# A change to a kernel

A Trainium2 kernel in raw Bass for eight cores. Each change is traced through the code before it is run; then its result is given, and at the end why.

## The inputs

From the reference program:

~~~python
kernel_name = 'mk_sandwich_d1_jaxref_1024_826f98'
def setup_inputs(seed: int = 0):
    np.random.seed(seed)
    _w = jnp.asarray
    def _L0_attn_setup():
        import math
        import jax, jax.numpy as jnp
        import numpy as np
        N_HEAD = 16
        STEP_DIM = 4
        def _make_mask(T):
            m = jnp.tril(jnp.ones((T, T), dtype=jnp.float32))
            cols = jnp.arange(T)
            keep_col = cols % STEP_DIM != STEP_DIM - 1
            return m * keep_col[None, :].astype(jnp.float32)
        key = jax.random.key(seed)
        ks = jax.random.split(key, 9)
        B, T, C = (2, 2048, 1024)
        s = 1.0 / math.sqrt(C)
        return {'x': jax.random.normal(ks[0], (B, T, C), dtype=jnp.float32), 'Wq': jax.random.normal(ks[1], (C, C), dtype=jnp.float32) * s, 'bq': jnp.zeros((C,), dtype=jnp.float32), 'Wk': jax.random.normal(ks[2], (C, C), dtype=jnp.float32) * s, 'bk': jnp.zeros((C,), dtype=jnp.float32), 'Wv': jax.random.normal(ks[3], (C, C), dtype=jnp.float32) * s, 'bv': jnp.zeros((C,), dtype=jnp.float32), 'Wp': jax.random.normal(ks[4], (C, C), dtype=jnp.float32) * s, 'bp': jnp.zeros((C,), dtype=jnp.float32)}
    _L0_attn_in = _L0_attn_setup()
    def _L0_ffn_setup():
        import jax, jax.numpy as jnp
        import numpy as np
        NUM_OPS, B, T, D = (8, 8, 512, 1024)
        key = jax.random.key(seed)
        k1, k2, k3, k4 = jax.random.split(key, 4)
        x = jax.random.normal(k1, (B, T, D), dtype=jnp.float32)
        W = jax.random.normal(k2, (NUM_OPS, D, D), dtype=jnp.float32) * 0.02
        b = jnp.zeros((NUM_OPS, D), dtype=jnp.float32)
        logits = 0.001 * jax.random.normal(k3, (NUM_OPS,), dtype=jnp.float32)
        u = jax.random.uniform(k4, (NUM_OPS,), dtype=jnp.float32, minval=1e-06, maxval=1.0 - 1e-06)
        return {'x': x, 'W': W, 'b': b, 'logits': logits, 'u': u}
    _L0_ffn_in = _L0_ffn_setup()
    _d = {
        "L0_attn_x": _L0_attn_in["x"],
        "L0_attn_Wq": _L0_attn_in["Wq"],
        "L0_attn_bq": _L0_attn_in["bq"],
        "L0_attn_Wk": _L0_attn_in["Wk"],
        "L0_attn_bk": _L0_attn_in["bk"],
        "L0_attn_Wv": _L0_attn_in["Wv"],
        "L0_attn_bv": _L0_attn_in["bv"],
        "L0_attn_Wp": _L0_attn_in["Wp"],
        "L0_attn_bp": _L0_attn_in["bp"],
        "L0_ffn_W": _L0_ffn_in["W"],
        "L0_ffn_b": _L0_ffn_in["b"],
        "L0_ffn_logits": _L0_ffn_in["logits"],
        "L0_ffn_u": _L0_ffn_in["u"],
    }
    _x0 = _d["L0_attn_x"]
    _d["L0_attn_x"] = jax.random.normal(jax.random.fold_in(jax.random.key(seed), 1), (4, 4096, 1024), dtype=_x0.dtype)
    del _x0
    return _d
~~~

## The kernel

This version passes the check below. Parts that the changes do not touch are left out, as marked.

~~~python
import numpy as np
import ml_dtypes
import concourse.bass as bass
import concourse.mybir as mybir
from concourse.bass_utils import run_bass_kernel_spmd
from concourse.bass_core_rust import IndirectOffsetOnAxis
F32 = mybir.dt.float32
BF16 = mybir.dt.bfloat16
I32 = mybir.dt.int32
AF = mybir.ActivationFunctionType
ALU = mybir.AluOpType
AX = mybir.AxisListType
B, T, C, H, D = 4, 4096, 1024, 16, 64
KT = 3072
TQ = 2048
NT = 4
EPS = 1e-5
SBUF_LOW = 2176
SBUF_HIGH = 229368
LOG8 = float(np.log(8.0))
BAND = 86
N0 = [0, 84, 170, 256, 340, 426]
DIAG = [[0], [1], [2, 5], [3, 4]]
def host_masks(r):
    m = np.zeros((128, 6, BAND), dtype=np.float32)
    for j in range(6):
        key = 128 * j + np.arange(128)
        pos = 4 * (key // 3) + key % 3
        query = 2 * (N0[j] + np.arange(BAND)) + r
        m[:, j, :] = pos[:, None] <= query[None, :]
    return np.ascontiguousarray(m.reshape(128, 6 * BAND))
def steps_of(t):
    full = [[(c, 0, 512, 0)] for c in range(6 * t)]
    diag = []
    for js in DIAG:
        off, parts = 0, []
        for j in js:
            parts.append((6 * t + j, N0[j], 512 - N0[j], off))
            off += 512 - N0[j]
        diag.append(parts)
    return full + diag
STEPS = []
FIRST, LAST = [], []
# ... lines 44 to 48 left out
NP = len(STEPS) // 2
BASE = [FIRST[8 * t] for t in range(NT)]
COUNT = [LAST[8 * t + 7] + 1 - FIRST[8 * t] for t in range(NT)]
TAIL = [12, 13, 14, 15]
def masked(s):
    k, parts = STEPS[s]
    return parts[0][0] >= 6 * (k // 8)
def unit_us(u):
    return {"K": 1.32, "Q": 1.73, "V": 1.73, "N": 0.4, "C": 0.2, "O": 1.73, "F": 1.73}[u[0]]
def proj_units(n):
    q = [("Q", n, e) for e in range(8)]
    k0, k1 = [[("K", g, e) for e in range(8)] for g in (2 * n, 2 * n + 1)]
    v0, v1 = [[("V", g, sc, eh) for sc in range(3) for eh in range(2)] for g in (2 * n, 2 * n + 1)]
    k0 = k0[:3] + [("N", "Q", n, 0)] + k0[3:6] + [("N", "Q", n, 1)] + k0[6:]
    v0 = v0[:3] + [("N", "K", 2 * n, 0)] + v0[3:5] + [("N", "K", 2 * n, 1)] + v0[5:]
    v1 = v1[:2] + [("N", "K", 2 * n + 1, 0)] + v1[2:4] + [("N", "K", 2 * n + 1, 1)] + v1[4:] + [("C", n)]
    return q + k0 + v0 + k1 + v1
def lead_units():
    t = [("T", i) for i in range(10)]
    k0, k1 = [[("K", g, e) for e in range(8)] for g in (0, 1)]
    q = [("Q", 0, e) for e in range(8)]
    v0, v1 = [[("V", g, sc, eh) for sc in range(3) for eh in range(2)] for g in (0, 1)]
    nk, nq = [("N", "K", g, h) for g in range(2) for h in range(2)], [("N", "Q", 0, h) for h in range(2)]
    out = t[:3] + k0[:4] + t[3:4] + k0[4:6] + t[4:5] + k0[6:] + t[5:6] + k1[:3] + nk[:1] + k1[3:] + nk[1:2]
    out += v0[:2] + t[6:7] + nk[2:3] + v0[2:4] + t[7:8] + nk[3:] + v0[4:] + t[8:9] + v1[:2] + t[9:]
    out += q + v1[2:3] + nq[:1] + v1[3:4] + nq[1:] + v1[4:5] + [("C", 0)] + v1[5:]
    return out
def post_units():
    o = [[("O", s, eh) for eh in range(2)] for s in range(16)]
    f = [[("F", s, eh) for eh in range(2)] for s in range(16)]
    mid = o[0] + o[1]
    for s in range(2, 12):
        mid += o[s] + f[s - 2]
    mid += f[10] + f[11]
    return mid
# ... lines 84 to 96 left out
def whole(u):
    return (u, 0, 8 if u[0] in "KQVOF" else 1)
def step_us(s):
    return sum(w for _, _, w, _ in STEPS[s][1]) / 512
def clock(fills):
    begin, end, now = [], {}, 0.0
    for m in range(NP):
        begin.append(now)
        wide = step_us(2 * m) + step_us(2 * m + 1)
        pe = 0.2 + 0.22 * wide
        for u, c0, c1 in fills.get(m, []):
            pe += unit_us(u) * (c1 - c0) / whole(u)[2]
            end[u] = now + pe
        pe += 0.1 + 0.44 * wide
        now += max(pe, 0.2 + 1.07 * wide)
    begin.append(now)
    return begin, end
def token_tiles():
    def kv(g):
        return [("kv", 384 * g + 128 * i, g % 2, 128 * i) for i in range(3)]
    def qt(n):
        return [("q", 512 * n + 128 * i, 2, 128 * i) for i in range(4)]
    out = kv(0) + kv(1) + qt(0)
    for n in range(1, 4):
        out += qt(n) + kv(2 * n) + kv(2 * n + 1)
    return out
TILES = token_tiles()
Q_TILE = [6, 10, 20, 30]
KV_TILE = [0, 3, 14, 17, 24, 27, 34, 37]
def make_order():
    ln = {i: [5.5, 8.2, 12.0, 26.0, 28.5, 31.0, 44.0, 47.0, 50.0, 53.0][i] for i in range(10)}
    come = {("K", 0, 0): 20.0, ("V", 0, 0, 0): 44.0, ("Q", 0, 0): 60.0}
    lead, end, now = lead_units(), {}, 0.0
    for u in lead:
        if u[0] == "T":
            now = max(now, ln[u[1]] + 4.3)
        now = max(now, come.get(u, 0.0))
        now += 0.8 if u[0] == "T" else unit_us(u)
        end[u] = now
    lead_us = now + 1.0
    ln = {i: x - lead_us for i, x in ln.items()}
    end = {u: x - lead_us for u, x in end.items()}
    fills = {}
    for t in range(3):
# ... lines 141 to 152 left out
    pe, dve, act, pool, sp = [], [], [], [], []
# ... lines 154 to 158 left out
    for m in range(NP):
        pe.append((m, "qk", m))
        for i, u in enumerate(fills.get(m, [])):
            pe.append((m + 0.1 + 0.01 * i, "unit", u))
        pe.append((m + 1.5, "pv", m))
    for i, s in enumerate(TAIL):
        pe.append((NP + 2.0 + 0.1 * i, "tailo", s))
        pe.append((NP + 3.0 + 0.1 * i, "tailf", s))
    squared = z_free = f_free = -200.0
    for u, x in end.items():
        if u[0] == "T":
            act.append((x + 0.1, "feature", u[1]))
        elif u[0] in "KQ":
            by_act = (u[1] // 2 if u[0] == "K" else u[1]) < 3
            (act if by_act else dve).append((x + 0.1, "evict", u))
        elif u[0] == "V":
            dve.append((x + 0.1, "evict", u))
        elif u[0] == "N":
            e4 = end[u[1], u[2], 4 * u[3] + 3]
            dve.append((max(e4 + 1.0, squared + 0.4), "square", u))
            squared = x
            dve.append((x + 0.1, "norm", u))
            if u[1:] in (("K", 3, 1), ("K", 5, 1), ("K", 7, 1), ("Q", 0, 1)):
                dve.append((x + 0.6, "bound", u[2] // 2))
        elif u[0] == "C":
            dve.append((x + 0.1, "cmax", u[1]))
            act.append((x + 0.6, "croot", u[1]))
            dve.append((x + 1.4, "negc", u[1]))
        elif u[0] == "O":
            x = max(x, z_free)
            dve.append((x + 0.2, "zadd", u[1:]))
            if u[2] == 1:
                z_free = x + 1.2 + 5.6
                dve.append((x + 1.2, "zstat", u[1]))
                act.append((x + 1.2 + 4.0, "zroot", u[1]))
                dve.append((x + 1.2 + 5.5, "x1", u[1]))
                act.append((x + 1.2 + 10.0, "x1root", u[1]))
                dve.append((x + 1.2 + 11.5, "ln3", u[1]))
                sp.append((x + 1.2 + 12.5, "turn", u[1]))
        elif u[0] == "F":
            x = max(x, f_free)
            dve.append((x + 0.2, "fadd", u[1:]))
            if u[2] == 1:
                f_free = x + 1.2 + 6.1
                dve.append((x + 1.2, "fstat", u[1]))
                act.append((x + 1.2 + 4.0, "froot", u[1]))
                dve.append((x + 1.2 + 6.0, "final", u[1]))
                sp.append((x + 1.2 + 9.0, "store", u[1]))
                if u[1] + 4 < 16:
                    sp.append((x + 1.2 + 12.0, "resid", u[1] + 4))
    for s in range(4):
        sp.append((start[3] - 1.0 + 0.01 * s, "resid", s))
    for i in range(40):
        x = ln[i]
        dve.append((x, "stats", i))
        if i < 10:
            act.append((x + 2.0, "rstd", i))
            dve.append((x + 3.3, "apply", i))
        else:
            act.append((x + 2.4, "rstd", i))
            dve.append((x + 4.3, "apply", i))
            sp.append((x + 5.3, "feature", i))
            if i + 3 < 40:
                sp.append((x + 5.2, "token", i + 3))
    sp.append((-400.0, "consts", 0))
    for i in range(10):
        sp.append((-399.0 + i, "token", i))
    sp.append((-396.5, "consts", 1))
    sp.append((-393.5, "consts", 2))
    for i in range(3):
        sp.append((-250.0 + i, "token", 10 + i))
    dve.append((-400.0, "fixed", 0))
    act.append((-400.0, "warm", 0))
    act.append((ln[9] + 3.0, "gumbel", 0))
    dve.append((ln[9] + 12.0, "select", 0))
    for m in range(NP):
        for a in range(2):
            x = begin[m] + 0.4 + 1.1 * a
            act.append((x, "exp", 2 * m + a))
            if masked(2 * m + a):
                pool.append((x + 1.1, "mask", 2 * m + a))
# ... lines 240 to 249 left out
    at = begin[NP] + 16.0
# ... lines 251 to 270 left out
PE_Q, DVE_Q, ACT_Q, POOL_Q, SP_Q = make_order()
def numbers(queue, *kinds):
    out = {}
    for _, kind, key in queue:
        if kind in kinds:
            out[key] = len(out) + 1
    return out
UNITS = [part[0] for _, kind, part in PE_Q if kind == "unit" and part[1] == 0]
UNIT_N = {u: i + 1 for i, u in enumerate(UNITS)}
LEAD = len(lead_units()) - 10
def bank_number(u):
    return (UNIT_N[u] - 1) % (4 if UNIT_N[u] <= LEAD else 2)
def banks_before():
    last, out = {}, {}
    for u in UNITS:
        if bank_number(u) in last:
            out[u] = last[bank_number(u)]
        last[bank_number(u)] = u
    return out
BEFORE = banks_before()
EVD_N = numbers(DVE_Q, "evict")
EVA_N = numbers(ACT_Q, "evict")
SQ_N = numbers(DVE_Q, "square")
SQUARES = list(SQ_N)
NORM_N = numbers(DVE_Q, "norm")
MASK_N = numbers(POOL_Q, "mask")
ZADD_N = numbers(DVE_Q, "zadd")
FADD_N = numbers(DVE_Q, "fadd")
BROWS = 16
def build_nc():
    nc = bass.Bass("TRN2", target_bir_lowering=False, dynamic_dma_scratch_size=2048)
    xq_d = nc.dram_tensor("xq", [TQ, C], F32, kind="ExternalInput").ap()
    xkv_d = nc.dram_tensor("xkv", [KT, C], F32, kind="ExternalInput").ap()
    wq_d = nc.dram_tensor("wq", [C, C], F32, kind="ExternalInput").ap()
    wk_d = nc.dram_tensor("wk", [C, C], F32, kind="ExternalInput").ap()
    wv_d = nc.dram_tensor("wv", [C, C], F32, kind="ExternalInput").ap()
    wp_d = nc.dram_tensor("wp", [C, C], F32, kind="ExternalInput").ap()
    bq_d = nc.dram_tensor("bq", [128, 8], F32, kind="ExternalInput").ap()
    bk_d = nc.dram_tensor("bk", [128, 8], F32, kind="ExternalInput").ap()
    bv_d = nc.dram_tensor("bv", [1, C], F32, kind="ExternalInput").ap()
    bp_d = nc.dram_tensor("bp", [1, C], F32, kind="ExternalInput").ap()
    wf_d = nc.dram_tensor("wf", [8 * C, C], F32, kind="ExternalInput").ap()
    bf_d = nc.dram_tensor("bf", [8, C], F32, kind="ExternalInput").ap()
    lu_d = nc.dram_tensor("lu", [1, 16], F32, kind="ExternalInput").ap()
    mk_d = nc.dram_tensor("mk", [128, 6 * BAND], F32, kind="ExternalInput").ap()
    out_d = nc.dram_tensor("out", [TQ, C], F32, kind="ExternalOutput").ap()
    zscr_d = nc.dram_tensor("zscr", [32, C], F32, kind="Internal").ap()
# ... lines 318 to 333 left out
    def sb(name, shape, dt):
        size = int(np.prod(shape[1:])) * (2 if dt == BF16 else 4)
        place[name] = top[0]
        top[0] += (size + 31) // 32 * 32
        assert top[0] <= SBUF_HIGH
        return nc.alloc_sbuf_tensor_at(name, shape, dt, offset=place[name])
    def over(name, shape, dt, home, skip=0):
        return nc.alloc_sbuf_tensor_at(name, shape, dt, offset=place[home] + skip)
    Ksb = sb("Ksb", [128, 8, 8, 384], BF16)
    Vsb = sb("Vsb", [128, 24, C], BF16)
    QY = sb("QY", [128, NT, 8, 512], BF16)
# ... lines 345 to 357 left out
    cbf = sb("cbf", [128, 352], BF16)
    cfs = sb("cfs", [128, 24], F32)
    bqc = sb("bqc", [128, 8], F32)
    bkc = sb("bkc", [128, 8], F32)
    cst = sb("cst", [128, 2], F32)
    lnst = sb("lnst", [128, 2, 16], F32)
    zst = sb("zst", [128, 2, 16], F32)
    xst = sb("xst", [128, 2, 16], F32)
    fst = sb("fst", [128, 2, 16], F32)
    sml = sb("sml", [128, 4, 2], F32)
    nkm = sb("nkm", [128, 2, 8], F32)
    nqm = sb("nqm", [128, 2], F32)
    dgt = sb("dgt", [128, 4], F32)
    prodm = sb("prodm", [128, 8], BF16)
    cc = sb("cc", [128, 8], F32)
# ... lines 373 to 389 left out
    ff = over("ff", [128, C], F32, "wvb", 12288)
    xr = [over(f"xr{i}", [128, C], F32, "fmA", 4096 * i) for i in range(3)] + [over("xr3", [128, C], F32, "ksq")]
    ln3 = over("ln3", [128, C], BF16, "bvb")
    ln3T = [over("ln3Ta", [128, 8, 128], BF16, "bvb", 2048), ln3Tb]
    brow = [over(f"brow{i}", [128, C], BF16, "QY", 2048 * i) for i in range(2)]
# ... lines 395 to 399 left out
    sps = [nc.alloc_psum_tensor(f"sps{i}", [128, 2, 512], F32) for i in range(2)]
    yzs = nc.alloc_psum_tensor("yz", [128, 2, 512], F32)
    yps, zps = yzs[:, 0, :], yzs[:, 1, :]
    pjs = nc.alloc_psum_tensor("pj", [128, 2, 512], F32)
# ... lines 404 to 406 left out
    def bank(u):
        return lead_banks[bank_number(u)]
    def sem(name):
        return nc.alloc_semaphore(name=name)
# ... lines 411 to 453 left out
    s_zback = [sem(f"s_zback{i}") for i in range(2)]
    s_ynorm = sem("s_ynorm")
    s_res = [sem(f"s_res{i}") for i in range(4)]
    s_zadd = sem("s_zadd")
    s_zbn = sem("s_zbn")
    s_zstat = sem("s_zstat")
    s_zlog = sem("s_zlog")
    s_zroot = sem("s_zroot")
    s_x1 = sem("s_x1")
    s_xbn = sem("s_xbn")
    s_xstat = sem("s_xstat")
    s_xlog = sem("s_xlog")
    s_xroot = sem("s_xroot")
    s_ln3 = sem("s_ln3")
    s_turn = [sem(f"s_turn{i}") for i in range(2)]
    s_fadd = sem("s_fadd")
    s_fbn = sem("s_fbn")
    s_fstat = sem("s_fstat")
    s_flog = sem("s_flog")
    s_froot = sem("s_froot")
    s_fin = sem("s_fin")
    s_done = sem("s_done")
    s_brow = sem("s_brow")
    s_ot = sem("s_ot")
    s_ft = sem("s_ft")
    s_tzbn = sem("s_tzbn")
# ... lines 480 to 495 left out
    def evicted(u):
        if u[0] in "KQV":
            return (s_eva, EVA_N[u]) if u in EVA_N else (s_evd, EVD_N[u])
        if u[0] == "N":
            return s_norm, NORM_N[u]
        if u[0] == "C":
            return s_cmax, u[1] + 1
        return (s_zadd, ZADD_N[u[1:]]) if u[0] == "O" else (s_fadd, FADD_N[u[1:]])
    def fm_view(i):
        _, _, slot, col = TILES[i]
        return fm[slot][:, :, col:col + 128]
    def x_of(i):
        return xs_lead[i] if i < 10 else xs_in[i % 3]
    def turn_bank(i):
        return sps[i % 2][:, (i // 2) % 2, :].bitcast(BF16).rearrange("p (c f) -> p c f", c=8)
    def tensor_engine():
        PE = nc.tensor
        def wait_tiles(first, count):
            if first < 10:
                PE.wait_ge(s_feat, first + count)
            else:
                for i in (first + count - 2, first + count - 1):
                    PE.wait_ge(s_fm[i % 2], 16 * (i // 2 - 4))
        def turnin(i):
            PE.wait_ge(s_apply, i + 1)
            if i >= 4:
                PE.wait_ge(s_feat, i - 3)
            for c in range(8):
                mm = PE.transpose(turn_bank(i)[:, c, :], tok[i % 2][:, 128 * c:128 * c + 128], cbf[:, 160:288])
            mm.then_inc(s_turnin, 1)
# ... lines 526 to 602 left out
        def qk_ready(t):
            for u in (("K", 2 * t, 7), ("K", 2 * t + 1, 7), ("Q", t, 7)):
                ev_sem, ev_n = evicted(u)
                PE.wait_ge(ev_sem, ev_n)
# ... lines 607 to 650 left out
        def tail_begin(s, eh):
            bank = tail_ps[s - 12][:, eh, :]
            PE.matmul(bank, bsel[:], brow[0][:, 512 * eh:512 * eh + 512], start=True, stop=False)
            for c in range(7):
                PE.matmul(bank, QY[:, 3, c, 128 * (s - 12):128 * (s - 11)],
                          wpb[:, c, 512 * eh:512 * eh + 512], start=False, stop=False)
        def tail_end(s, eh):
            PE.matmul(tail_ps[s - 12][:, eh, :], QY[:, 3, 7, 128 * (s - 12):128 * (s - 11)],
                      wpb[:, 7, 512 * eh:512 * eh + 512], start=False, stop=True).then_inc(s_ot, 1)
# ... lines 660 to 684 left out
        def tail_f(s):
            PE.wait_ge(s_turn[s % 2], 16 * (s // 2 + 1))
            for eh in range(2):
                bank = tail_ps[s - 12][:, eh, :]
                PE.matmul(bank, bsel[:], brow[1][:, 512 * eh:512 * eh + 512], start=True, stop=False)
                for c in range(8):
                    mm = PE.matmul(bank, ln3T[s % 2][:, c, :], wfb[:, c, 512 * eh:512 * eh + 512],
                                   start=False, stop=(c == 7))
                mm.then_inc(s_ft, 1)
        PE.wait_ge(s_cbf, 16)
        for _, kind, key in PE_Q:
# ... lines 696 to 708 left out
    def vector_engine():
        V = nc.vector
        def stats(i):
            x, st = x_of(i), lnst[:, i % 2, :]
            if i < 10:
                V.wait_ge(s_lead[i], 16)
            else:
                V.wait_ge(s_tok[i % 3], 16 * ((i - 10) // 3 + 1))
            V.bn_stats(out=st[:, 0:6], in_=x[:, 0:512]).then_inc(s_bn, 1)
            V.bn_stats(out=st[:, 6:12], in_=x[:, 512:1024]).then_inc(s_bn, 1)
            V.wait_ge(s_bn, 2 * i + 2)
            V.bn_aggr(out=st[:, 12:14], in_=st[:, 0:12]).then_inc(s_stat, 1)
        def apply(i):
            st = lnst[:, i % 2, :]
            V.wait_ge(s_rstd, i + 1)
            if i >= 12:
                V.wait_ge(s_fm[i % 2], 16 * (i // 2 - 5))
            elif i >= 2:
                V.wait_ge(s_turnin, i - 1)
            V.tensor_scalar(out=tok[i % 2][:], in0=x_of(i)[:], scalar1=st[:, 12:13], scalar2=st[:, 15:16],
                            op0=ALU.subtract, op1=ALU.mult).then_inc(s_apply, 1)
        def evict(u):
            ps = bank(u)
            V.wait_ge(s_unit, UNIT_N[u])
            if u[0] == "V":
                _, g, sc, eh = u
                if u == ("V", 0, 0, 0):
                    V.wait_ge(s_bv, 16)
                V.tensor_tensor(out=Vsb[:, 3 * g + sc, 512 * eh:512 * eh + 512], in0=ps[:],
                                in1=bvb[:, 512 * eh:512 * eh + 512], op=ALU.add).then_inc(s_evd, 1)
            elif u[0] == "K":
                _, g, e = u
                V.tensor_scalar(out=Ksb[:, g, e, :], in0=ps[:, 0:384], scalar1=bkc[:, e:e + 1], scalar2=None,
                                op0=ALU.add).then_inc(s_evd, 1)
            else:
                _, t, e = u
                V.tensor_scalar(out=QY[:, t, e, :], in0=ps[:], scalar1=bqc[:, e:e + 1], scalar2=None,
                                op0=ALU.add).then_inc(s_evd, 1)
        def square(u):
            _, what, n, half = u
            ev_sem, ev_n = evicted((what, n, 4 * half + 3))
            V.wait_ge(ev_sem, ev_n)
            if SQ_N[u] > 1:
                V.wait_ge(s_unit, UNIT_N[SQUARES[SQ_N[u] - 2]])
            if what == "K":
                src = Ksb[:, n, 4 * half:4 * half + 4, :].rearrange("p e f -> p (e f)")
                V.tensor_tensor(out=ksq[:, 0:1536], in0=src, in1=src, op=ALU.mult).then_inc(s_sq, 1)
            else:
                src = QY[:, n, 4 * half:4 * half + 4, :].rearrange("p e f -> p (e f)")
                V.tensor_tensor(out=ksq[:], in0=src, in1=src, op=ALU.mult).then_inc(s_sq, 1)
        def norm(u):
            _, what, n, half = u
            ps = bank(u)
            V.wait_ge(s_unit, UNIT_N[u])
            if what == "K":
                V.reduce_max(out=nkm[:, half, n:n + 1], in_=ps[:, 0:384], axis=AX.X).then_inc(s_norm, 1)
            else:
                V.reduce_max(out=nqm[:, half:half + 1], in_=ps[:], axis=AX.X).then_inc(s_norm, 1)
        def bound(n):
            V.wait_ge(s_norm, max(NORM_N["N", "K", 2 * n + 1, 1], NORM_N["N", "Q", n, 1]))
            V.reduce_max(out=dgt[:, 0:2], in_=nkm[:, :, 0:2 * n + 2], axis=AX.X).then_inc(s_bnd, 1)
            V.wait_ge(s_bnd, 4 * n + 1)
            V.tensor_tensor(out=dgt[:, 2:4], in0=dgt[:, 0:2], in1=nqm[:], op=ALU.mult).then_inc(s_bnd, 1)
            V.wait_ge(s_bnd, 4 * n + 2)
            for h in range(2):
                V.tensor_scalar(out=prodm[:, 4 * h:4 * h + 4], in0=cfs[:, 16 + 4 * h:20 + 4 * h],
                                scalar1=dgt[:, 2 + h:3 + h], scalar2=None, op0=ALU.mult).then_inc(s_bnd, 1)
        def cmax(n):
            V.wait_ge(s_unit, UNIT_N["C", n])
            V.tensor_scalar(out=cc[:], in0=bank(("C", n))[:, 0:8], scalar1=1e-12, scalar2=None,
                            op0=ALU.max).then_inc(s_cmax, 1)
        def negate(n):
            V.wait_ge(s_croot, n + 1)
            V.tensor_scalar(out=negc[:, 8 * n:8 * n + 8], in0=cc[:], scalar1=0.5, scalar2=-1.0,
                            op0=ALU.add, op1=ALU.mult).then_inc(s_negc, 1)
# ... lines 784 to 803 left out
        def ycopy(k):
            V.wait_ge(s_pv, LAST[k] + 1)
            if k >= 2:
                V.wait_ge(s_ynorm, k - 1)
            V.tensor_copy(out=yev[:, k % 2, :], in_=yps[:]).then_inc(s_ycopy, 1)
            V.tensor_copy(out=zev[:, k % 2, :], in_=zps[:]).then_inc(s_zcopy, 1)
        def zinv(k):
            V.wait_ge(s_zrow[k % 2], 32 * (k // 2 + 1))
            V.tensor_tensor(out=zi[:, k % 2, 0, :], in0=zr[:, k % 2, 0, :], in1=zr[:, k % 2, 1, :],
                            op=ALU.add).then_inc(s_zsum, 1)
            V.wait_ge(s_zsum, k + 1)
            V.reciprocal(out=zi[:, k % 2, 1, :], in_=zi[:, k % 2, 0, :]).then_inc(s_zinv, 1)
        def ynorm(k):
            t, hp = k // 8, k % 8
            V.wait_ge(s_zback[k % 2], 32 * (k // 2 + 1))
            V.tensor_tensor(out=QY[:, t, hp, :], in0=yev[:, k % 2, :], in1=zb[:, k % 2, :],
                            op=ALU.mult).then_inc(s_ynorm, 1)
        def zadd(key):
            s, eh = key
            u = ("O", s, eh)
            if u == ("O", 0, 0):
                V.wait_ge(s_bp, 16)
            V.wait_ge(s_unit, UNIT_N[u])
            if s > 0:
                V.wait_ge(s_x1, 2 * s - 1)
                V.wait_ge(s_zbn, 2 * s - 1 + eh)
            V.tensor_tensor(out=zf[:, 512 * eh:512 * eh + 512], in0=bank(u),
                            in1=bpb[:, 512 * eh:512 * eh + 512], op=ALU.add).then_inc(s_zadd, 1)
        def zstat(s):
            st = zst[:, s % 2, :]
            for eh in range(2):
                V.wait_ge(s_zadd, ZADD_N[s, eh])
                V.bn_stats(out=st[:, 6 * eh:6 * eh + 6], in_=zf[:, 512 * eh:512 * eh + 512]).then_inc(s_zbn, 1)
            V.wait_ge(s_zbn, 2 * s + 2)
            V.bn_aggr(out=st[:, 12:14], in_=st[:, 0:12]).then_inc(s_zstat, 1)
        def x1(s):
            st, xt = zst[:, s % 2, :], xst[:, s % 2, :]
            V.wait_ge(s_zroot, s + 1)
            V.wait_ge(s_res[s % 4], 16 * (s // 4 + 1))
            V.scalar_tensor_tensor(out=xr[s % 4][:], in0=zf[:], scalar=st[:, 15:16], in1=xr[s % 4][:],
                                   op0=ALU.mult, op1=ALU.add).then_inc(s_x1, 1)
            V.tensor_tensor(out=sml[:, s % 4, 0:1], in0=st[:, 12:13], in1=st[:, 15:16], op=ALU.mult).then_inc(s_x1, 1)
            V.wait_ge(s_x1, 2 * s + 1)
            for eh in range(2):
                V.bn_stats(out=xt[:, 6 * eh:6 * eh + 6], in_=xr[s % 4][:, 512 * eh:512 * eh + 512]).then_inc(s_xbn, 1)
            V.wait_ge(s_xbn, 2 * s + 2)
            V.bn_aggr(out=xt[:, 12:14], in_=xt[:, 0:12]).then_inc(s_xstat, 1)
        def layer3(s):
            xt = xst[:, s % 2, :]
            V.wait_ge(s_xroot, s + 1)
            if s > 0:
                V.wait_ge(s_turn[(s - 1) % 2], 16 * ((s - 1) // 2 + 1))
            V.tensor_scalar(out=ln3[:], in0=xr[s % 4][:], scalar1=xt[:, 12:13], scalar2=xt[:, 15:16],
                            op0=ALU.subtract, op1=ALU.mult).then_inc(s_ln3, 1)
        def fadd(key):
            s, eh = key
            u = ("F", s, eh)
            if u == ("F", 0, 0):
                V.wait_ge(s_bf, 16)
            V.wait_ge(s_unit, UNIT_N[u])
            if s > 0:
                V.wait_ge(s_fin, 2 * s - 1)
            V.tensor_tensor(out=ff[:, 512 * eh:512 * eh + 512], in0=bank(u),
                            in1=bfb[:, 512 * eh:512 * eh + 512], op=ALU.add).then_inc(s_fadd, 1)
        def fstat(s):
            st = fst[:, s % 2, :]
            for eh in range(2):
                V.wait_ge(s_fadd, FADD_N[s, eh])
                V.bn_stats(out=st[:, 6 * eh:6 * eh + 6], in_=ff[:, 512 * eh:512 * eh + 512]).then_inc(s_fbn, 1)
            V.wait_ge(s_fbn, 2 * s + 2)
            V.bn_aggr(out=st[:, 12:14], in_=st[:, 0:12]).then_inc(s_fstat, 1)
        def final(s):
            st, x = fst[:, s % 2, :], xr[s % 4]
            V.wait_ge(s_froot, s + 1)
            V.scalar_tensor_tensor(out=x[:], in0=ff[:], scalar=st[:, 15:16], in1=x[:],
                                   op0=ALU.mult, op1=ALU.add).then_inc(s_fin, 1)
            V.scalar_tensor_tensor(out=sml[:, s % 4, 1:2], in0=st[:, 12:13], scalar=st[:, 15:16],
                                   in1=sml[:, s % 4, 0:1], op0=ALU.mult, op1=ALU.add).then_inc(s_fin, 1)
            V.wait_ge(s_fin, 2 * s + 2)
            V.tensor_scalar(out=x[:], in0=x[:], scalar1=sml[:, s % 4, 1:2], scalar2=None,
                            op0=ALU.subtract).then_inc(s_done, 1)
        def tail_z(s):
            j = s - 12
            for eh in range(2):
                V.wait_ge(s_ot, 2 * j + eh + 1)
                V.bn_stats(out=tst[:, j, 6 * eh:6 * eh + 6], in_=tail_ps[j][:, eh, :]).then_inc(s_tzbn, 1)
            V.wait_ge(s_tzbn, 2 * j + 2)
            V.bn_aggr(out=tst[:, j, 12:14], in_=tst[:, j, 0:12]).then_inc(s_tzst, 1)
        def tail_x(s):
            j = s - 12
            x, st = xr[s % 4][:].rearrange("p (a f) -> p a f", a=2), tst[:, j, :]
            V.wait_ge(s_tzroot, j + 1)
            V.wait_ge(s_res[s % 4], 16 * (s // 4 + 1))
# ... lines 897 to 907 left out
        def tail_fs(s):
            j = s - 12
            for eh in range(2):
                V.wait_ge(s_ft, 2 * j + eh + 1)
                V.bn_stats(out=tst[:, j, 32 + 6 * eh:38 + 6 * eh], in_=tail_ps[j][:, eh, :]).then_inc(s_tfbn, 1)
            V.wait_ge(s_tfbn, 2 * j + 2)
            V.bn_aggr(out=tst[:, j, 44:46], in_=tst[:, j, 32:44]).then_inc(s_tfst, 1)
        def tail_last(s):
            j, x = s - 12, xr[s % 4]
            V.wait_ge(s_tfroot, 3 * j + 1)
            for eh in range(2):
                half = x[:, 512 * eh:512 * eh + 512]
                V.scalar_tensor_tensor(out=half, in0=tail_ps[j][:, eh, :], scalar=tst[:, j, 47:48], in1=half,
                                       op0=ALU.mult, op1=ALU.add).then_inc(s_tfin, 1)
        for _, kind, key in DVE_Q:
            if kind == "fixed":
                V.memset(cst[:, 0:1], EPS).then_inc(s_fixed, 1)
                V.memset(cst[:, 1:2], -LOG8).then_inc(s_fixed, 1)
            elif kind == "select":
                V.wait_ge(s_const, 48)
# ... lines 928 to 954 left out
            elif kind == "x1":
                x1(key)
            elif kind == "ln3":
                layer3(key)
            elif kind == "fadd":
                fadd(key)
            elif kind == "fstat":
                fstat(key)
            elif kind == "final":
                final(key)
            elif kind == "tailz":
                tail_z(key)
# ... lines 967 to 972 left out
    def scalar_engine():
        A = nc.scalar
        def rstd(i):
            st = lnst[:, i % 2, :]
            A.wait_ge(s_stat, i + 1)
            A.activation(out=st[:, 14:15], in_=st[:, 13:14], func=AF.Ln, bias=cst[:, 0:1],
                         scale=1.0).then_inc(s_logv, 1)
            A.wait_ge(s_logv, i + 1)
            A.activation(out=st[:, 15:16], in_=st[:, 14:15], func=AF.Exp, scale=-0.5).then_inc(s_rstd, 1)
        def feature(i):
            A.wait_ge(s_turnin, i + 1)
            A.activation(out=fm_view(i), in_=turn_bank(i), func=AF.Copy).then_inc(s_feat, 1)
        def zroot(s):
            st = zst[:, s % 2, :]
            A.wait_ge(s_zstat, s + 1)
            A.activation(out=st[:, 14:15], in_=st[:, 13:14], func=AF.Ln, bias=cst[:, 0:1],
                         scale=1.0).then_inc(s_zlog, 1)
            A.wait_ge(s_zlog, s + 1)
            A.activation(out=st[:, 15:16], in_=st[:, 14:15], func=AF.Exp, scale=-0.5).then_inc(s_zroot, 1)
        def x1root(s):
            st = xst[:, s % 2, :]
            A.wait_ge(s_xstat, s + 1)
            A.activation(out=st[:, 14:15], in_=st[:, 13:14], func=AF.Ln, bias=cst[:, 0:1],
                         scale=1.0).then_inc(s_xlog, 1)
            A.wait_ge(s_xlog, s + 1)
            A.activation(out=st[:, 15:16], in_=st[:, 14:15], func=AF.Exp, scale=-0.5).then_inc(s_xroot, 1)
        def froot(s):
            st = fst[:, s % 2, :]
            A.wait_ge(s_fstat, s + 1)
            A.activation(out=st[:, 14:15], in_=st[:, 13:14], func=AF.Ln, bias=cst[:, 0:1],
                         scale=1.0).then_inc(s_flog, 1)
            A.wait_ge(s_flog, s + 1)
            A.activation(out=st[:, 15:16], in_=st[:, 14:15], func=AF.Exp, scale=-0.5).then_inc(s_froot, 1)
        def evict(u):
            ps = bank(u)
            if u == ("K", 0, 0):
                A.wait_ge(s_const, 48)
            A.wait_ge(s_unit, UNIT_N[u])
            if u[0] == "K":
                _, g, e = u
                A.activation(out=Ksb[:, g, e, :], in_=ps[:, 0:384], func=AF.Identity,
                             bias=bkc[:, e:e + 1], scale=1.0).then_inc(s_eva, 1)
            else:
                _, t, e = u
                A.activation(out=QY[:, t, e, :], in_=ps[:], func=AF.Identity,
                             bias=bqc[:, e:e + 1], scale=1.0).then_inc(s_eva, 1)
        def croot(n):
            A.wait_ge(s_cmax, n + 1)
            A.activation(out=cc[:], in_=cc[:], func=AF.Ln).then_inc(s_clog, 1)
            A.wait_ge(s_clog, n + 1)
            A.activation(out=cc[:], in_=cc[:], func=AF.Exp, scale=0.5, bias=cst[:, 1:2]).then_inc(s_croot, 1)
        def exp(s):
            k, parts = STEPS[s]
            wide = sum(w for _, _, w, _ in parts)
            if s == 2 * FIRST[k] and k % 8 == 0:
                A.wait_ge(s_negc, k // 8 + 1)
            A.wait_ge(s_qk, s + 1)
            if s >= 4:
                A.wait_ge(s_pv, s // 2 - 1)
            A.activation(out=Pr[:, s % 4, :, 0:wide], in_=sps[s % 2][:, :, 0:wide], func=AF.Exp,
                         bias=negc[:, k:k + 1], scale=0.125).then_inc(s_exp, 1)
        def tail_zroot(s):
            st = tst[:, s - 12, :]
            A.wait_ge(s_tzst, s - 11)
            A.activation(out=st[:, 14:15], in_=st[:, 13:14], func=AF.Ln, bias=cst[:, 0:1],
                         scale=1.0).then_inc(s_tzlog, 1)
            A.wait_ge(s_tzlog, s - 11)
            A.activation(out=st[:, 15:16], in_=st[:, 14:15], func=AF.Exp, scale=-0.5).then_inc(s_tzroot, 1)
        def tail_ln(s):
            j, st = s - 12, tst[:, s - 12, :]
            A.wait_ge(s_txst, 2 * j + 2)
            A.activation(out=st[:, 30:31], in_=st[:, 29:30], func=AF.Ln, bias=cst[:, 0:1],
                         scale=1.0).then_inc(s_txlog, 1)
            A.wait_ge(s_txlog, j + 1)
            A.activation(out=st[:, 31:32], in_=st[:, 30:31], func=AF.Exp, scale=-0.5).then_inc(s_txroot, 1)
            A.wait_ge(s_txroot, 2 * j + 1)
            A.activation(out=st[:, 50:51], in_=st[:, 49:50], func=AF.Identity,
                         scale=st[:, 31:32]).then_inc(s_txroot, 1)
            if s == 13:
                A.wait_ge(s_x1, 23)
# ... lines 1053 to 1055 left out
            A.activation(out=ln3t[s % 2][:], in_=xr[s % 4][:], func=AF.Identity, bias=st[:, 50:51],
                         scale=st[:, 31:32]).then_inc(s_tln, 1)
        def tail_froot(s):
            j, st = s - 12, tst[:, s - 12, :]
            A.wait_ge(s_tfst, j + 1)
            A.activation(out=st[:, 46:47], in_=st[:, 45:46], func=AF.Ln, bias=cst[:, 0:1],
                         scale=1.0).then_inc(s_tflog, 1)
            A.wait_ge(s_tflog, j + 1)
            A.activation(out=st[:, 47:48], in_=st[:, 46:47], func=AF.Exp, scale=-0.5).then_inc(s_tfroot, 1)
            A.wait_ge(s_tfroot, 3 * j + 1)
            A.activation(out=st[:, 51:52], in_=st[:, 44:45], func=AF.Identity, bias=st[:, 48:49],
                         scale=st[:, 47:48]).then_inc(s_tfroot, 1)
            A.wait_ge(s_tfroot, 3 * j + 2)
            A.activation(out=st[:, 52:53], in_=st[:, 51:52], func=AF.Identity, scale=-1.0).then_inc(s_tfroot, 1)
        def tail_out(s):
            j, x = s - 12, xr[s % 4]
            A.wait_ge(s_tfroot, 3 * j + 3)
            for eh in range(2):
                half = x[:, 512 * eh:512 * eh + 512]
                A.wait_ge(s_tfin, 2 * j + eh + 1)
                A.activation(out=half, in_=half, func=AF.Identity, bias=tst[:, j, 52:53],
                             scale=1.0).then_inc(s_tdone, 1)
        for _, kind, key in ACT_Q:
            if kind == "warm":
                A.wait_ge(s_fixed, 2)
                A.activation(out=gt[:, 0:1], in_=cst[:, 0:1], func=AF.Ln).then_inc(s_warm, 1)
            elif kind == "feature":
                feature(key)
            elif kind == "gumbel":
                A.wait_ge(s_lu, 16)
                A.wait_ge(s_warm, 1)
                A.activation(out=gt[:, 0:8], in_=lub[:, 8:16], func=AF.Ln).then_inc(s_gum, 1)
                A.wait_ge(s_gum, 1)
                A.activation(out=gt[:, 8:16], in_=gt[:, 0:8], func=AF.Ln, scale=-1.0).then_inc(s_gum, 1)
            elif kind == "rstd":
                rstd(key)
            elif kind == "evict":
                evict(key)
            elif kind == "croot":
                croot(key)
            elif kind == "exp":
                exp(key)
            elif kind == "zroot":
                zroot(key)
            elif kind == "x1root":
                x1root(key)
            elif kind == "froot":
                froot(key)
            elif kind == "zrow":
                A.wait_ge(s_zcopy, key + 1)
                for a in range(2):
                    A.dma_start(out=zr[:, key % 2, a, :], in_=zev[64 * a:64 * a + 64:32, key % 2, :]
                                ).then_inc(s_zrow[key % 2], 16)
            elif kind == "zout":
# ... lines 1110 to 1127 left out
    def pool_engine():
        G = nc.gpsimd
        def mask(s):
            k, parts = STEPS[s]
            G.wait_ge(s_exp, s + 1)
            for i, (c, _, _, off) in enumerate(parts):
                j = c - 6 * (k // 8)
                view = Pr[:, s % 4, :, off:off + BAND]
                op = G.tensor_tensor(out=view, in0=view, in1=mk[:, j:j + 1, :].broadcast_to([128, 2, BAND]),
                                     op=ALU.mult)
            op.then_inc(s_mask, 1)
        def load_rows(name, dst, src, h):
            G.dma_start(out=dst[:, 4 * h:4 * h + 4, :],
                        in_=src[512 * h:512 * h + 512, :].rearrange("(c p) f -> p c f", p=128)
                        ).then_inc(s_w[name, h], 16)
# ... lines 1143 to 1162 left out
        def bias_select():
            G.wait_ge(s_brow, 12)
            G.memset(bsel[:], 0.0).then_inc(s_brow, 1)
            for i, p in enumerate((0, 32, 64)):
                G.wait_ge(s_brow, 13 + i)
                G.memset(bsel[p:p + 1, :], 1.0).then_inc(s_brow, 1)
            G.wait_ge(s_brow, BROWS)
        for _, kind, key in POOL_Q:
# ... lines 1171 to 1203 left out
    def sync_engine():
        S = nc.sync
# ... lines 1206 to 1219 left out
        def feature(i):
            what, row, slot, _ = TILES[i]
            S.wait_ge(s_apply, i + 1)
            if what == "q" and row >= 512:
                S.wait_ge(s_unit, UNIT_N["Q", row // 512 - 1, 7])
            if what == "kv" and row >= 768:
                S.wait_ge(s_unit, UNIT_N["V", row // 384 - 2, 2, 1])
            S.dma_start(out=fm_view(i), in_=tok[i % 2][:], transpose=True).then_inc(s_fm[i % 2], 16)
        for _, kind, key in SP_Q:
# ... lines 1229 to 1261 left out
            elif kind == "resid":
                if key == 0:
                    S.wait_ge(s_unit, UNIT_N["V", 7, 2, 1])
                if key >= 4:
                    S.wait_ge(s_out[key % 4], 16 * (key // 4))
                S.dma_start(out=xr[key % 4][:], in_=xq_d[128 * key:128 * key + 128, :]).then_inc(s_res[key % 4], 16)
            elif kind == "turn":
                if key < 12:
                    S.wait_ge(s_ln3, key + 1)
                else:
                    S.wait_ge(s_tln, key - 11)
# ... lines 1273 to 1278 left out
            elif kind == "tailstore":
                for eh in range(2):
                    S.wait_ge(s_tdone, 2 * (key - 12) + eh + 1)
                    S.dma_start(out=out_d[128 * key:128 * key + 128, 512 * eh:512 * eh + 512],
                                in_=xr[key % 4][:, 512 * eh:512 * eh + 512]).then_inc(s_out[key % 4], 16)
            else:
                S.wait_ge(s_done, key + 1)
                S.dma_start(out=out_d[128 * key:128 * key + 128, :], in_=xr[key % 4][:]).then_inc(s_out[key % 4], 16)
        for i in range(4):
            S.wait_ge(s_out[i], 80)
# ... lines 1289 to 1294 left out
_NC_CACHE = {}
def _get_nc():
    if "nc" not in _NC_CACHE:
        _NC_CACHE["nc"] = build_nc()
    return _NC_CACHE["nc"]
# ... lines 1300 to 1340 left out
~~~

## The check

Each version is built for the chip and then run in the instruction-level simulator with its race detector on. The run must end, and the outputs must be finite and agree with the reference within bounds. A version can fail by a data race, a semaphore race, a deadlock, NaN or inf, wrong values, a read of memory that it has not written, or a refusal by the build. The simulator fills memory that was never written with NaN and refuses most reads of bytes that still belong to an earlier tile.

## Change 1, to the kernel above

~~~diff
--- before.py
+++ after.py
@@ -184,28 +184,29 @@
             dve.append((x + 0.1, "cmax", u[1]))
             act.append((x + 0.6, "croot", u[1]))
             dve.append((x + 1.4, "negc", u[1]))
-        elif u[0] == "O":
-            x = max(x, z_free)
-            dve.append((x + 0.2, "zadd", u[1:]))
-            if u[2] == 1:
-                z_free = x + 1.2 + 5.6
-                dve.append((x + 1.2, "zstat", u[1]))
-                act.append((x + 1.2 + 4.0, "zroot", u[1]))
-                dve.append((x + 1.2 + 5.5, "x1", u[1]))
-                act.append((x + 1.2 + 10.0, "x1root", u[1]))
-                dve.append((x + 1.2 + 11.5, "ln3", u[1]))
-                sp.append((x + 1.2 + 12.5, "turn", u[1]))
-        elif u[0] == "F":
-            x = max(x, f_free)
-            dve.append((x + 0.2, "fadd", u[1:]))
-            if u[2] == 1:
-                f_free = x + 1.2 + 6.1
-                dve.append((x + 1.2, "fstat", u[1]))
-                act.append((x + 1.2 + 4.0, "froot", u[1]))
-                dve.append((x + 1.2 + 6.0, "final", u[1]))
-                sp.append((x + 1.2 + 9.0, "store", u[1]))
-                if u[1] + 4 < 16:
-                    sp.append((x + 1.2 + 12.0, "resid", u[1] + 4))
+    for b in range(14):
+        if b < 12:
+            for eh in range(2):
+                dve.append((max(end["O", b, eh], z_free) + 0.2 + 0.1 * eh, "zadd", (b, eh)))
+            dve.append((max(end["O", b, 1], z_free) + 1.0, "zstat", b))
+        at = max(end["O", b, 1], z_free) if b < 12 else 0.0
+        if b >= 2:
+            for eh in range(2):
+                dve.append((max(end["F", b - 2, eh], f_free) + 0.2 + 0.1 * eh, "fadd", (b - 2, eh)))
+            dve.append((max(end["F", b - 2, 1], f_free) + 1.0, "fstat", b - 2))
+            at = max(at, end["F", b - 2, 1], f_free)
+        act.append((at + 3.4, "roots", b))
+        if 1 <= b < 13:
+            dve.append((at + 4.2, "ln3", b - 1))
+            sp.append((at + 5.1, "turn", b - 1))
+        if b < 12:
+            dve.append((at + 5.1, "x1", b))
+            z_free = at + 6.5
+        if b >= 2:
+            dve.append((at + 8.3, "final", b - 2))
+            f_free = at + 9.6
+            sp.append((at + 10.8, "store", b - 2))
+            sp.append((at + 14.0, "resid", b + 2))
     for s in range(4):
         sp.append((start[3] - 1.0 + 0.01 * s, "resid", s))
     for i in range(40):
@@ -361,9 +362,7 @@
     bkc = sb("bkc", [128, 8], F32)
     cst = sb("cst", [128, 2], F32)
     lnst = sb("lnst", [128, 2, 16], F32)
-    zst = sb("zst", [128, 2, 16], F32)
-    xst = sb("xst", [128, 2, 16], F32)
-    fst = sb("fst", [128, 2, 16], F32)
+    rst = sb("rst", [128, 2, 3, 16], F32)
     sml = sb("sml", [128, 4, 2], F32)
     nkm = sb("nkm", [128, 2, 8], F32)
     nqm = sb("nqm", [128, 2], F32)
@@ -457,20 +456,16 @@
     s_zadd = sem("s_zadd")
     s_zbn = sem("s_zbn")
     s_zstat = sem("s_zstat")
-    s_zlog = sem("s_zlog")
-    s_zroot = sem("s_zroot")
+    s_rootlog = sem("s_rootlog")
+    s_root = sem("s_root")
     s_x1 = sem("s_x1")
     s_xbn = sem("s_xbn")
     s_xstat = sem("s_xstat")
-    s_xlog = sem("s_xlog")
-    s_xroot = sem("s_xroot")
     s_ln3 = sem("s_ln3")
     s_turn = [sem(f"s_turn{i}") for i in range(2)]
     s_fadd = sem("s_fadd")
     s_fbn = sem("s_fbn")
     s_fstat = sem("s_fstat")
-    s_flog = sem("s_flog")
-    s_froot = sem("s_froot")
     s_fin = sem("s_fin")
     s_done = sem("s_done")
     s_brow = sem("s_brow")
@@ -830,27 +825,29 @@
             V.tensor_tensor(out=zf[:, 512 * eh:512 * eh + 512], in0=bank(u),
                             in1=bpb[:, 512 * eh:512 * eh + 512], op=ALU.add).then_inc(s_zadd, 1)
         def zstat(s):
-            st = zst[:, s % 2, :]
+            st = rst[:, s % 2, 0, :]
             for eh in range(2):
                 V.wait_ge(s_zadd, ZADD_N[s, eh])
                 V.bn_stats(out=st[:, 6 * eh:6 * eh + 6], in_=zf[:, 512 * eh:512 * eh + 512]).then_inc(s_zbn, 1)
             V.wait_ge(s_zbn, 2 * s + 2)
             V.bn_aggr(out=st[:, 12:14], in_=st[:, 0:12]).then_inc(s_zstat, 1)
         def x1(s):
-            st, xt = zst[:, s % 2, :], xst[:, s % 2, :]
-            V.wait_ge(s_zroot, s + 1)
+            st, xt = rst[:, s % 2, 0, :], rst[:, (s + 1) % 2, 1, :]
+            V.wait_ge(s_root, s + 1)
             V.wait_ge(s_res[s % 4], 16 * (s // 4 + 1))
             V.scalar_tensor_tensor(out=xr[s % 4][:], in0=zf[:], scalar=st[:, 15:16], in1=xr[s % 4][:],
                                    op0=ALU.mult, op1=ALU.add).then_inc(s_x1, 1)
             V.tensor_tensor(out=sml[:, s % 4, 0:1], in0=st[:, 12:13], in1=st[:, 15:16], op=ALU.mult).then_inc(s_x1, 1)
             V.wait_ge(s_x1, 2 * s + 1)
+            if s >= 2:
+                V.wait_ge(s_ln3, s - 1)
             for eh in range(2):
                 V.bn_stats(out=xt[:, 6 * eh:6 * eh + 6], in_=xr[s % 4][:, 512 * eh:512 * eh + 512]).then_inc(s_xbn, 1)
             V.wait_ge(s_xbn, 2 * s + 2)
             V.bn_aggr(out=xt[:, 12:14], in_=xt[:, 0:12]).then_inc(s_xstat, 1)
         def layer3(s):
-            xt = xst[:, s % 2, :]
-            V.wait_ge(s_xroot, s + 1)
+            xt = rst[:, (s + 1) % 2, 1, :]
+            V.wait_ge(s_root, s + 2)
             if s > 0:
                 V.wait_ge(s_turn[(s - 1) % 2], 16 * ((s - 1) // 2 + 1))
             V.tensor_scalar(out=ln3[:], in0=xr[s % 4][:], scalar1=xt[:, 12:13], scalar2=xt[:, 15:16],
@@ -866,15 +863,15 @@
             V.tensor_tensor(out=ff[:, 512 * eh:512 * eh + 512], in0=bank(u),
                             in1=bfb[:, 512 * eh:512 * eh + 512], op=ALU.add).then_inc(s_fadd, 1)
         def fstat(s):
-            st = fst[:, s % 2, :]
+            st = rst[:, s % 2, 2, :]
             for eh in range(2):
                 V.wait_ge(s_fadd, FADD_N[s, eh])
                 V.bn_stats(out=st[:, 6 * eh:6 * eh + 6], in_=ff[:, 512 * eh:512 * eh + 512]).then_inc(s_fbn, 1)
             V.wait_ge(s_fbn, 2 * s + 2)
             V.bn_aggr(out=st[:, 12:14], in_=st[:, 0:12]).then_inc(s_fstat, 1)
         def final(s):
-            st, x = fst[:, s % 2, :], xr[s % 4]
-            V.wait_ge(s_froot, s + 1)
+            st, x = rst[:, s % 2, 2, :], xr[s % 4]
+            V.wait_ge(s_root, s + 3)
             V.scalar_tensor_tensor(out=x[:], in0=ff[:], scalar=st[:, 15:16], in1=x[:],
                                    op0=ALU.mult, op1=ALU.add).then_inc(s_fin, 1)
             V.scalar_tensor_tensor(out=sml[:, s % 4, 1:2], in0=st[:, 12:13], scalar=st[:, 15:16],
@@ -982,27 +979,19 @@
         def feature(i):
             A.wait_ge(s_turnin, i + 1)
             A.activation(out=fm_view(i), in_=turn_bank(i), func=AF.Copy).then_inc(s_feat, 1)
-        def zroot(s):
-            st = zst[:, s % 2, :]
-            A.wait_ge(s_zstat, s + 1)
-            A.activation(out=st[:, 14:15], in_=st[:, 13:14], func=AF.Ln, bias=cst[:, 0:1],
-                         scale=1.0).then_inc(s_zlog, 1)
-            A.wait_ge(s_zlog, s + 1)
-            A.activation(out=st[:, 15:16], in_=st[:, 14:15], func=AF.Exp, scale=-0.5).then_inc(s_zroot, 1)
-        def x1root(s):
-            st = xst[:, s % 2, :]
-            A.wait_ge(s_xstat, s + 1)
-            A.activation(out=st[:, 14:15], in_=st[:, 13:14], func=AF.Ln, bias=cst[:, 0:1],
-                         scale=1.0).then_inc(s_xlog, 1)
-            A.wait_ge(s_xlog, s + 1)
-            A.activation(out=st[:, 15:16], in_=st[:, 14:15], func=AF.Exp, scale=-0.5).then_inc(s_xroot, 1)
-        def froot(s):
-            st = fst[:, s % 2, :]
-            A.wait_ge(s_fstat, s + 1)
-            A.activation(out=st[:, 14:15], in_=st[:, 13:14], func=AF.Ln, bias=cst[:, 0:1],
-                         scale=1.0).then_inc(s_flog, 1)
-            A.wait_ge(s_flog, s + 1)
-            A.activation(out=st[:, 15:16], in_=st[:, 14:15], func=AF.Exp, scale=-0.5).then_inc(s_froot, 1)
+        def roots(b):
+            lo, hi = (0 if b < 12 else 1 if b < 13 else 2), (3 if b >= 2 else b + 1)
+            if b < 12:
+                A.wait_ge(s_zstat, b + 1)
+            if 1 <= b < 13:
+                A.wait_ge(s_xstat, b)
+            if b >= 2:
+                A.wait_ge(s_fstat, b - 1)
+            st = rst[:, b % 2, lo:hi, :]
+            A.activation(out=st[:, :, 14:15], in_=st[:, :, 13:14], func=AF.Ln, bias=cst[:, 0:1],
+                         scale=1.0).then_inc(s_rootlog, 1)
+            A.wait_ge(s_rootlog, b + 1)
+            A.activation(out=st[:, :, 15:16], in_=st[:, :, 14:15], func=AF.Exp, scale=-0.5).then_inc(s_root, 1)
         def evict(u):
             ps = bank(u)
             if u == ("K", 0, 0):
@@ -1095,12 +1084,8 @@
                 croot(key)
             elif kind == "exp":
                 exp(key)
-            elif kind == "zroot":
-                zroot(key)
-            elif kind == "x1root":
-                x1root(key)
-            elif kind == "froot":
-                froot(key)
+            elif kind == "roots":
+                roots(key)
             elif kind == "zrow":
                 A.wait_ge(s_zcopy, key + 1)
                 for a in range(2):
~~~

### Trace

1. The diff, in order.
 - `make_order`: the per-unit "O"/"F" branches become one loop `for b in range(14)`, which emits zadd/zstat for b, fadd/fstat/final/store for b-2, one ACT "roots" b, ln3/turn for b-1, x1 for b and resid for b+2.
 - SBUF: `zst`, `xst` and `fst` become `rst` [128, 2, 3, 16].
 - Semaphores: `s_zlog`, `s_zroot`, `s_xlog`, `s_xroot`, `s_flog` and `s_froot` go; `s_rootlog` and `s_root` come.
 - DVE: zstat uses slot (s%2, 0), x1 writes statistics to ((s+1)%2, 1), fstat uses (s%2, 2). Their waits on roots become `s_root` s+1, s+2, s+3, and x1 gains a wait on `s_ln3`.
 - ACT: three root functions become `roots(b)`, with matching dispatch.

2. Space: three tiles of 2·16·4 = 128 bytes become one of 2·3·16·4 = 384 bytes. The total is unchanged and 384 is a multiple of 32, so later placements do not move.

3. Slots of `roots(b)`: `lo, hi` is (0,1) at b=0, (0,2) at b=1, (0,3) for b=2..11, (1,3) at b=12, (2,3) at b=13.
 - b=0 waits `s_zstat` 1 and reads rst[0, 0], written by zstat(0).
 - b=1 waits `s_zstat` 2 and `s_xstat` 1. It reads rst[1, 0] from zstat(1) and rst[1, 1] from x1(0), whose slot is (0+1)%2 = 1.
 - b=6 waits 7, 6, 5. It reads rst[0, 0] from zstat(6), rst[0, 1] from x1(5), rst[0, 2] from fstat(4).
 - b=12 waits `s_xstat` 12 and `s_fstat` 11: x1(11) in rst[0, 1], fstat(10) in rst[0, 2].
 - b=13 waits `s_fstat` 12: fstat(11) in rst[1, 2].
 Every column 13 that is read has its `bn_aggr` awaited, so nothing unwritten enters Ln.

4. Consumers. One `s_root` increment per call gives 14 in all. x1(s) waits s+1, hence roots(s); layer3(s) waits s+2, hence roots(s+1); final(s) waits s+3, hence roots(s+2). The last values are 12, 13 and 14, so none exceeds the supply. Exp waits `s_rootlog` b+1 for Ln, which closes the ACT read-after-write.

5. Operand legality: `st[:, :, 14:15]` is [128, n, 1] with element step 16 within the partition; dim 0 remains the partition. Input and output shapes agree, the bias is `cst[:, 0:1]`, and the scales are immediates. ACT may read and write SBUF. `cst` was awaited by "warm" (`s_fixed` 2), placed at -400 on ACT. No illegal operand appears.

6. Can statistics be overwritten before their readers finish?
 - Slot 0: zstat(s) follows zadd(s), which waits `s_x1` 2s-1. That is beyond 2(s-2)+2 = 2s-2, so both reads by x1(s-2) are complete.
 - Slot 1: x1(s) writes the slot layer3(s-2) reads. The added `V.wait_ge(s_ln3, s - 1)` covers layer3(s-2), whose count is s-1. At s=2 it waits 1; at s=11, 10. For s=0 and 1 there is no earlier user.
 - Slot 2: fadd(s) waits `s_fin` 2s-1, beyond final(s-2)'s 2s-2, before fstat(s) writes.
 Each bank of columns is ordered by a semaphore, not by mere DVE order.

7. ACT columns 14 and 15: could roots(b) overwrite a 15 still being read? Its awaited statistics come after the waits of step 6. Slot 0 comes through zstat(b); slot 1 through x1(b-1), which waited for layer3(b-3); slot 2 through fstat(b-2), which followed final(b-4). Column 14 is safe against Exp(b-2) because x1(b-1), final(b-3) or another awaited DVE step has already waited on `s_root`. This holds at b=12 and 13 through x1(11) and final(10).

8. Data buffers. `zf` is rewritten by zadd(s) after x1(s-1)'s first instruction (2s-1) and the `s_zbn` wait. `ff` waits `s_fin` 2s-1. `ln3` still waits for turn(s-1). `xr[s%4]`: resid indices b+2 for b=2..13 are 4..15, each after its `s_out` value; x1(s) waits `s_res`. `sml[s%4]` is rewritten by x1(s+4) after resid(s+4), store(s), `s_done` and hence `s_fin` 2s+2. layer3(s) reads `xr` after roots(s+1), which waited for x1(s)'s aggregate. These close.

9. Is the DVE order itself consistent? For a steady b≥2 starting at time `at`: zadd, zstat, fadd and fstat by at+1.0; roots at+3.4; ln3(b-1) at+4.2; x1(b) at+5.1; final(b-2) at+8.3. The next block's z work starts no earlier than at+6.7, its F work no earlier than at+9.8. zadd(b+1) may precede final(b-2), but it needs only x1(b) and O(b+1). roots(b+1) is placed at least at+13.0 and needs fstat(b-1), placed earlier. ln3(b-1) precedes x1(b), so the new self-wait on `s_ln3` is always met.

10. Does grouping create a cycle? F(b-2) needs turn(b-2), which needs ln3(b-2), which needs roots(b-1). That needs zstat(b-1), xstat(b-2) and fstat(b-3), all from earlier blocks. `post_units` issues O(b) before F(b-2), and F(b-1) only after O(b+1). At b=13, F(11) needs ln3(11), roots(12), fstat(10), with no circle. SP: store(b-2) at+10.8 precedes resid(b+2) at+14.0 and turn(b) at at least at+14.7. The store waits only for final(b-2), which does not need turn(b).

11. Interleaving with attention: could roots or ln3 lag behind ACT or DVE work that needs PE past F(b-1)? The recurrence allows a block every 9.6 µs. Four O/F units take 6.92 µs of pure PE work, but they are fills inside pairs costing at least 0.2 + 1.07·2 = 2.34 µs at full width. Tight packing could make the queue lag. How fills are spread lies in left-out lines of `make_order` and `spread`; tail placement is partly hidden too. Tile 3 has 22 steps for each of 8 pairs, thus 88 pairs of steps, near 190 µs or more, so 12 blocks fit with about 15 µs each if spread. No printed line forms the cycle.

12. Forecast: no fault follows from the printed lines. The residual risk is the queue placement against unseen fills and tail. The riskiest new access is x1(s) writing rst[(s+1)%2, 1] that layer3(s-2) reads, closed by `V.wait_ge(s_ln3, s - 1)`. A pass is expected.

Verdict before the run: it passes the check (chance of passing: 87 in 100).

### Result

The version deadlocked.

~~~text
DeadlockException: Deadlock detected!
simulate(): machine quiescent with 5 timeline(s) still parked — deadlock:
  Core 0: ACT waits for PE, PE waits for SP, SP waits for DVE, DVE waits for ACT.
  Core 0: ACT is stuck at I-10294 (EventSemaphore, just before kernel.py:1021): s_qk (Sem159) is 408 and must be >= 409. PE I-6786 (Matmult, kernel.py:595) would add 1, but comes 19 instructions after I-6767, where PE is stuck; 7 more instructions would add to it.
  Core 0: PE is stuck at I-6767 (EventSemaphore, just before kernel.py:579): s_turn1 (Sem187) is 80 and must be >= 96. SP I-11357 (DmaTransposeAnt, kernel.py:1263) would add 16, but comes 2 instructions after I-11355, where SP is stuck; 2 more instructions would add to it.
  Core 0: SP is stuck at I-11355 (EventSemaphore, just before kernel.py:1263): s_ln3 (Sem185) is 11 and must be >= 12. DVE I-8516 (TensorScalarPtr, kernel.py:853) would add 1, but comes 2 instructions after I-8514, where DVE is stuck.
  Core 0: DVE is stuck at I-8514 (EventSemaphore, just before kernel.py:853): s_root (Sem181) is 12 and must be >= 13. ACT I-10304 (Activation, kernel.py:994) would add 1, but comes 10 instructions after I-10294, where ACT is stuck; 1 more instruction would add to it.
  Core 0: PL is stuck at I-10821 (EventSemaphore, just before kernel.py:1121): s_exp (Sem160) is 408 and must be >= 413. ACT I-10296 (Activation, kernel.py:1021) would add 1, but comes 2 instructions after I-10294, where ACT is stuck; 7 more instructions would add to it.
~~~

## Trying a fix

Step 11 asks the right question and answers it wrongly. PE waits at F(11) for `s_turn1` 96, SP for `s_ln3` 12, DVE in layer3(11) for `s_root` 13. That increment, `roots(12)`, is queued on ACT behind exp(408), whose `s_qk` 409 PE would add after F(11). `post_units` ends F9, F10, F11, yet `at = max(at, end["F", b - 2, 1], f_free)` places roots(12) at least 3.4 after F(10,1), although F(11) follows F(10) directly and needs that root. roots(11), F(9) and F(10) have the same shape and escaped only by placement. The repair can let each shared root precede its F by a whole F. Grouping F(b-3) with O(b) does this for both and keeps one Ln/Exp pair; final then goes before x1, freeing `ff` earlier.

~~~diff
--- before.py
+++ after.py
@@ -185,5 +185,5 @@
             act.append((x + 0.6, "croot", u[1]))
             dve.append((x + 1.4, "negc", u[1]))
-    for b in range(14):
+    for b in range(15):
         if b < 12:
             for eh in range(2):
@@ -191,9 +191,9 @@
             dve.append((max(end["O", b, 1], z_free) + 1.0, "zstat", b))
         at = max(end["O", b, 1], z_free) if b < 12 else 0.0
-        if b >= 2:
+        if b >= 3:
             for eh in range(2):
-                dve.append((max(end["F", b - 2, eh], f_free) + 0.2 + 0.1 * eh, "fadd", (b - 2, eh)))
-            dve.append((max(end["F", b - 2, 1], f_free) + 1.0, "fstat", b - 2))
-            at = max(at, end["F", b - 2, 1], f_free)
+                dve.append((max(end["F", b - 3, eh], f_free) + 0.2 + 0.1 * eh, "fadd", (b - 3, eh)))
+            dve.append((max(end["F", b - 3, 1], f_free) + 1.0, "fstat", b - 3))
+            at = max(at, end["F", b - 3, 1], f_free)
         act.append((at + 3.4, "roots", b))
         if 1 <= b < 13:
@@ -201,11 +201,11 @@
             sp.append((at + 5.1, "turn", b - 1))
         if b < 12:
-            dve.append((at + 5.1, "x1", b))
-            z_free = at + 6.5
-        if b >= 2:
-            dve.append((at + 8.3, "final", b - 2))
-            f_free = at + 9.6
-            sp.append((at + 10.8, "store", b - 2))
-            sp.append((at + 14.0, "resid", b + 2))
+            dve.append((at + 7.6, "x1", b))
+            z_free = at + 9.0
+        if b >= 3:
+            dve.append((at + 5.1, "final", b - 3))
+            f_free = at + 6.4
+            sp.append((at + 7.6, "store", b - 3))
+            sp.append((at + 10.8, "resid", b + 1))
     for s in range(4):
         sp.append((start[3] - 1.0 + 0.01 * s, "resid", s))
@@ -864,5 +864,5 @@
                             in1=bfb[:, 512 * eh:512 * eh + 512], op=ALU.add).then_inc(s_fadd, 1)
         def fstat(s):
-            st = rst[:, s % 2, 2, :]
+            st = rst[:, (s + 1) % 2, 2, :]
             for eh in range(2):
                 V.wait_ge(s_fadd, FADD_N[s, eh])
@@ -871,6 +871,6 @@
             V.bn_aggr(out=st[:, 12:14], in_=st[:, 0:12]).then_inc(s_fstat, 1)
         def final(s):
-            st, x = rst[:, s % 2, 2, :], xr[s % 4]
-            V.wait_ge(s_root, s + 3)
+            st, x = rst[:, (s + 1) % 2, 2, :], xr[s % 4]
+            V.wait_ge(s_root, s + 4)
             V.scalar_tensor_tensor(out=x[:], in0=ff[:], scalar=st[:, 15:16], in1=x[:],
                                    op0=ALU.mult, op1=ALU.add).then_inc(s_fin, 1)
@@ -981,11 +981,11 @@
             A.activation(out=fm_view(i), in_=turn_bank(i), func=AF.Copy).then_inc(s_feat, 1)
         def roots(b):
-            lo, hi = (0 if b < 12 else 1 if b < 13 else 2), (3 if b >= 2 else b + 1)
+            lo, hi = (0 if b < 12 else 1 if b < 13 else 2), (3 if b >= 3 else min(b + 1, 2))
             if b < 12:
                 A.wait_ge(s_zstat, b + 1)
             if 1 <= b < 13:
                 A.wait_ge(s_xstat, b)
-            if b >= 2:
-                A.wait_ge(s_fstat, b - 1)
+            if b >= 3:
+                A.wait_ge(s_fstat, b - 2)
             st = rst[:, b % 2, lo:hi, :]
             A.activation(out=st[:, :, 14:15], in_=st[:, :, 13:14], func=AF.Ln, bias=cst[:, 0:1],
~~~

roots(12) now needs only F(9), with all of F(10) between it and F(11); roots(11) needs F(8). Fifteen calls supply the largest wait, final(11)'s 15, and fstat(s) writes the parity that roots(s+3) reads. `s_fin` and `s_ln3` still guard reuse, and space is unchanged. final, store and resid of most blocks come later, so `ff` and its banks are held longer; an unseen attention or tail placement could still close another cycle, but a pass is more likely. Chance of passing: 80 in 100.

The patched version passed the check.

The run confirms that the new grouping, together with the earlier place of "final" in its block, clears the ring; the patched version was not run on a chip. Every fstat is still awaited, but by the next `roots` call: roots(12) no longer waits for F(10), and there are fifteen `roots` for fourteen. Where roots(12) stands among ACT's exps still depends on the fills, which are left out, so the printed lines alone do not prove that the ring cannot close. Putting "final" before "x1" was not tested alone, nor was the claim about roots(11), which rests partly on left-out fills. The forecast's "needs only F(9)" holds among F units: roots(12) also waits `s_xstat` 12.

## Why change 1 failed

The rule comes from the code and the message: a wait stalls all that its queue holds behind it. Before the change ln3(11) was protected in that `x1root` waited for `s_xstat` alone, so the root for x1(11) did not itself wait for F(10).

A chip would hang as well: the Trainium skill calls the ScalarE and VectorE queues strict FIFO and lists unsatisfiable waits as a cause of hangs.

The trace in hindsight. Step 10 fails. It says F(b-1) is issued "only after O(b+1)", which is false at the end: O stops at 11 in `post_units`, and `mid += f[10] + f[11]` puts F(10) and F(11) straight after F(9). It then found "no circle" for F(11) by following data dependencies and never placed `roots(12)` among ACT's exps.

Step 9 had the number: successive `roots` are placed at least 13.0 - 3.4 = 9.6 µs apart through `f_free`, while PE units do not move with `f_free`. Step 11 raised this very lag, but dismissed it with "about 15 µs each if spread", an average that ignores the last blocks without O units.

The exact packing is left out, so the printed lines do not prove the hang, yet the adjacency and the new wait were enough not to forecast a pass. The slot checks of step 6 and step 2's bytes hold, and the patched version keeps both.

To carry over. When separate small computations are merged into one instruction that waits for all inputs, check every trip of the software pipeline, the last ones included: place the merged instruction among its queue's other waits, and see whether a wait ahead of it needs work that another queue holds behind a consumer of the merged result.
